# A change to a kernel

A Trainium2 kernel in raw Bass. Each change is traced through the code before it is run; then its result is given, and at the end why.

## The inputs

The reference program's inputs, by name, type and shape:

~~~text
x: float32 [2, 1024, 256]
ctx_1024: float32 [2, 77, 256]
mask_Bx1xS2_if1: int32 [2, 1, 77]
L0_attn_w_attn: float32 [256, 768]
L0_attn_b_attn: float32 [768]
L0_attn_w_proj: float32 [256, 256]
L0_attn_b_proj: float32 [256]
L0_xattn_Wq: float32 [256, 256]
L0_xattn_bq: float32 [256]
L0_xattn_Wk: float32 [256, 256]
L0_xattn_bk: float32 [256]
L0_xattn_Wv: float32 [256, 256]
L0_xattn_bv: float32 [256]
L0_xattn_Wo: float32 [256, 256]
L0_xattn_bo: float32 [256]
L0_ffn_centroids: float32 [8, 256]
L0_ffn_ln_g: float32 [8, 256]
L0_ffn_ln_b: float32 [8, 256]
L0_ffn_w1: float32 [8, 1024, 256]
L0_ffn_b1: float32 [8, 1024]
L0_ffn_w2: float32 [8, 256, 1024]
L0_ffn_b2: float32 [8, 256]
L1_attn_W_qkv: float32 [256, 3072]
L1_attn_b_qkv: float32 [3072]
L1_attn_W_out: float32 [1024, 256]
L1_attn_b_out: float32 [256]
L1_xattn_w_q: float32 [256, 256]
L1_xattn_b_q: float32 [256]
L1_xattn_w_k: float32 [256, 256]
L1_xattn_b_k: float32 [256]
L1_xattn_w_v: float32 [256, 256]
L1_xattn_b_v: float32 [256]
L1_xattn_w_o: float32 [256, 256]
L1_xattn_b_o: float32 [256]
L1_ffn_ln1_w: float32 [256]
L1_ffn_ln2_w: float32 [256]
L1_ffn_wq: float32 [256, 256]
L1_ffn_wk: float32 [256, 256]
L1_ffn_wv: float32 [256, 256]
L1_ffn_wo: float32 [256, 256]
L1_ffn_gate_w: float32 [8, 256]
L1_ffn_w1: float32 [8, 512, 256]
L1_ffn_w2: float32 [8, 256, 512]
L1_ffn_w3: float32 [8, 512, 256]
~~~

## The kernel

This version passes the check below. Parts that the changes do not touch are left out, as marked.

~~~python
import numpy as np
import concourse.bass as bass
from concourse import mybir
from contextlib import ExitStack
F32 = mybir.dt.float32
BF16 = mybir.dt.bfloat16
I32 = mybir.dt.int32
ALU = mybir.AluOpType
ACT = mybir.ActivationFunctionType
AX = mybir.AxisListType
B, S, D = 2, 1024, 256
T = B * S
P = 128
NT = T // P
KD = D // P
C = 256
NC = T // C
CT = C // P
SC = 77
HEADS = 16
E = 8
R = 256
# ... lines 23 to 59 left out
def wait(eng, sem, value):
    if not isinstance(value, int) or value > 0:
        eng.wait_ge(sem, value)
class Stage:
    def __init__(self, nc, name):
        self.nc, self.name, self.ctx, self.sems = nc, name, ExitStack(), []
    def __enter__(self):
        return self
    def __exit__(self, *_):
        if self.sems:
            self.nc.clear_and_free_semaphores(self.sems)
            self.nc.all_engine_barrier()
        self.ctx.close()
    def sb(self, name, shape, dt=F32):
        return self.ctx.enter_context(self.nc.sbuf_tensor(f"{self.name}_{name}", shape, dt))
    def ps(self, name, shape, dt=F32):
        return self.ctx.enter_context(self.nc.psum_tensor(f"{self.name}_{name}", shape, dt))
    def sem(self, name):
        self.sems.append(self.nc.alloc_semaphore(name=f"{self.name}_{name}"))
        return self.sems[-1]
    def block(self):
        return self.nc.Block()
def setup_stage(nc, G, x):
    with Stage(nc, "init") as st:
        filled, shaped, done = st.sem("filled"), st.sem("shaped"), st.sem("done")
        mS = st.sb("maskS", [P, P])
        mT = st.sb("maskT", [P, P])
        with st.block() as block:
            @block.sync
            def _(sp):
                sp.dma_start(G["X"][:], x.rearrange("(t p) d -> p t d", p=P)).then_inc(G["x_loaded"], 16)
# ... lines 91 to 108 left out
            def _(dve):
                dve.wait_ge(shaped, 5)
                dve.tensor_copy(G["identb"][:], G["ident"][:])
                dve.tensor_copy(G["maskS"][:], mS[:])
                dve.tensor_copy(G["maskT"][:], mT[:]).then_inc(done, 1)
def token_stage(nc, G, tag, *, norm, attn=None, resid=None, units=(), rope=False, wide=None,
# ... lines 115 to 123 left out
    NU = n_units + n_rot + n_rows_units
    SETS = [list(range(s, min(s + 4, n_units))) for s in range(0, n_units, 4)]
    NS = len(SETS)
    USET = len(SETS[0]) if SETS else 0
    RP = 4 if NU >= 4 else 2
# ... lines 129 to 176 left out
        loads, first_loads = [], []
# ... lines 178 to 272 left out
            def _(pool):
                if outs is None and not NS or wide is not None:
                    return
                def step(front, middle, back):
                    if back:
                        store_sets(pool, back)
                    if middle:
                        store_values(pool, middle)
                in_stages(pool, NC, step)
                all_stored(pool)
# ... lines 283 to 517 left out
def context_stage(nc, G, tag, ctxT, layers, mask, mask_out):
    W = B * SC
    NL = len(layers)
# ... lines 521 to 525 left out
        parts = [st.sb(f"parts{l}", [P, KD, 3, W], BF16) for l in range(NL)]
# ... lines 527 to 531 left out
        loaded, ready, stored, done = st.sem("loaded"), st.sem("ready"), st.sem("stored"), st.sem("done")
# ... lines 533 to 562 left out
            def _(pe):
                pe.wait_ge(loaded, n_loads)
                for l in range(NL):
                    for m in range(KD):
                        for k in range(KD):
                            pe.matmul(psK[l][m][:, 0:W], wks[l][:, k, m * P:(m + 1) * P], cT[:, k, :],
                                      start=(k == 0), stop=(k == KD - 1))
                    for b in range(B):
                        for k in range(KD):
                            mm = pe.matmul(psV[l][b][0:SC, 0:D], cT[:, k, b * SC:(b + 1) * SC], wvs[l][:, k, :],
                                           start=(k == 0), stop=(k == KD - 1))
                    mm.then_inc(ready, 1)
# ... lines 575 to 605 left out
Q_PARTS = (0, 0, 1, 1, 0, 2)
K_PARTS = (0, 1, 0, 1, 2, 0)
def spread(costs_front, costs_back, first):
    work, total = np.cumsum(costs_back[first:]), sum(costs_front)
    done = np.cumsum(costs_front)
    return [0] * first + [int(np.searchsorted(done, w / work[-1] * total * (1 + 1e-9), side="right")) for w in work]
def attention_stage(nc, G, tag, *, q, k, v, o, causal=False, cross=False, mask=None, sums=None):
    H, hd = 4, 16
    n_groups = (HEADS // H) * B
    KT = [(0, SC)] if cross else [(i * P, P) for i in range(S // P)]
    NK = SC if cross else S
    QT = S // P
    scale = float(hd) ** -0.5
# ... lines 619 to 622 left out
    NS = len(units1)
    ugs = [(qh, i, max(0, k0 - 512 * qh) if causal else 0) for qh in range(2) for i, (k0, _) in enumerate(KT)
           if not causal or k0 < 512 * (qh + 1)]
    NUG, NST = len(ugs), len(ugs) * H
    HALF = [ug[0] for ug in ugs].index(1) * H
    RING = 3
    VC = H * (hd + 1)
    VT = 1 if cross else QT
    n_turns = 1 if cross else 2
    TR = H * QT // n_turns
    if not cross:
        due = spread([(t + 1) * P if causal else S for t, _ in units1],
                     [512 - ugs[u // H][2] for u in range(NST)], 5)
        INVERT_AT = NS // 2 if causal else NS // 4
    with Stage(nc, tag) as st:
        qs = [st.sb(f"qs{p}", [P, 2, H, 512], BF16) for p in range(3)]
        ks = [st.sb(f"ks{p}", [P, H, SC] if cross else [P, 2, H, 512], BF16) for p in range(3)]
        vs = [st.sb(f"vs{p}", [P, VT, H, hd + 1]) for p in range(3)]
        pr = [st.sb(f"probs{r}", [P, H, 512]) for r in range(RING)]
        osb = [st.sb(f"osb{p}", [P, S]) for p in range(3)]
# ... lines 643 to 647 left out
            rec = st.sb("rec", [P, S])
        on = [st.sb(f"on{p}", [P, S]) for p in range(3)]
        if sums is not None:
            sm, inv = st.sb("sums", [P, H * S // P]), st.sb("inverses", [P, H * S // P])
        mx = st.sb("mx", [P, 2, H, QT // 2])
        neg = st.sb("neg", [TR, P])
        nres = st.sb("nres", [TR, P])
        nparts = [[st.sb(f"nparts{p}{w}", [TR, 3, P], BF16) for w in range(n_turns)] for p in range(3)]
        ps1 = [st.ps(f"rows{p}", [P, S]) for p in range(2)]
        ps2 = [st.ps(f"cols{p}", [P, 512]) for p in range(2)]
        psO = st.ps("out", [P, S])
        ld = [st.sem(f"loaded{p}") for p in range(3)]
        mld = [[st.sem(f"max_placed{p}{w}") for w in range(n_turns)] for p in range(3)]
        if sums is not None:
            sums_out, sums_in = st.sem("sums_out"), st.sem("sums_in")
            inv_out, inv_in = st.sem("inverses_out"), st.sem("inverses_in")
        ones_set = [st.sem("first_ones_set"), st.sem("other_ones_set")]
        out_zeroed = st.sem("out_zeroed")
        s_ready, s_free = st.sem("rows_ready"), st.sem("rows_free")
        mt_ready, mt_done, neg_ready = st.sem("max_turned"), st.sem("max_read"), st.sem("neg_ready")
        st_ready, ex_done, pv_done = st.sem("cols_ready"), st.sem("exp_done"), st.sem("pv_done")
        o_copied = st.sem("out_copied")
        o_turned, q_done, o_back = st.sem("out_turned"), st.sem("out_q_done"), st.sem("out_turned_back")
        n_st = 1 if cross else H
        rec_done, o_done = st.sem("sums_inverted"), st.sem("out_done")
        stored = [st.sem(f"stored{p}") for p in range(3)]
        n_ld = 2 * len(Q_PARTS) + (mask is not None) + 1
        with st.block() as block:
# ... lines 676 to 697 left out
                def exchange(g, p):
                    sp.wait_ge(o_copied, g + 1)
                    sp.dma_start(sums[0, p].rearrange("(h t) -> h t", h=H), osb[p][hd:P:32, :]).then_inc(sums_out, 16)
                    sp.wait_ge(sums_out, 16 * (g + 1))
                    sp.dma_start(sm[:], sums[0, p].rearrange("(p x) -> p x", p=P)).then_inc(sums_in, 16)
                    sp.wait_ge(rec_done, g + 1)
                    sp.dma_start(sums[1, p].rearrange("(p x) -> p x", p=P), inv[:]).then_inc(inv_out, 16)
                    sp.wait_ge(inv_out, 16 * (g + 1))
                    wait(sp, o_done, g)
                    for h in range(H):
                        sp.dma_start(rec[32 * h:32 * h + hd, :], sums[1, p, h * S:(h + 1) * S].partition_broadcast(hd)
                                     ).then_inc(inv_in, 16)
                def place(piece, w):
                    g, p, r = piece
                    sp.wait_ge(neg_ready, n_turns * g + w + 1)
                    for i in range(3):
                        dst = qs[p][K1 + i:K1 + i + 1]
                        dst = dst if n_turns == 1 else dst[:, w:w + 1]
                        sp.dma_start(dst.rearrange("p a h (t q) -> p (a h t) q", q=P),
                                     nparts[p][w][:, i, :]).then_inc(mld[p][w], 16)
# ... lines 718 to 810 left out
                def turn_max(front, w):
                    g = front[0]
                    pe.wait_ge(s_free, g * NS + (w + 1) * NS // n_turns)
                    part = (mx[:] if n_turns == 1 else mx[:, w:w + 1]).rearrange("p a h t -> p (a h t)")
                    pe.transpose(ps1[1 - cross][0:TR, 0:P], part, G["ident"][:]).then_inc(mt_ready, 1)
# ... lines 816 to 906 left out
            def _(act):
# ... lines 908 to 911 left out
                def step(front, back):
# ... lines 913 to 915 left out
                    for u in range(NST):
                        ug, h = u // H, u % H
                        qh, i, c0 = ugs[ug]
                        rows = KT[i][1]
# ... lines 920 to 922 left out
                        act.activation(pr[ug % RING][0:rows, h, c0:512], ps2[u % 2][0:rows, 0:512 - c0], ACT.Exp,
                                       scale=scale).then_inc(ex_done, 1)
                    act.wait_ge(pv_done, (g + 1) * NUG)
# ... lines 926 to 928 left out
                    else:
                        wait(act, o_done, g - 1)
                    act.activation(osb[p][:], psO[:], ACT.Copy).then_inc(o_copied, 1)
# ... lines 932 to 935 left out
            def _(dve):
# ... lines 937 to 940 left out
                dve.memset(G["tick"][:], 0.0).then_inc(ones_set[0], 1)
                dve.memset(psO[:], 0.0).then_inc(out_zeroed, 1)
                def invert_sums(g):
                    dve.wait_ge(sums_in, 16 * (g + 1))
                    wait(dve, inv_out, 16 * g)
                    dve.reciprocal(inv[:], sm[:]).then_inc(rec_done, 1)
                def divide(g):
# ... lines 948 to 952 left out
                    for a in range(2):
                        tiles = slice(QT // 2 * a, QT // 2 * (a + 1))
                        ins = dve.tensor_tensor(on_q[:, :, a], turned[:, tiles, :, 0:hd],
                                                inv_q[:, tiles].broadcast_to([P, QT // 2, H, hd]), ALU.mult)
                    ins.then_inc(q_done, 1)
                def negate_max(front, w):
                    g, p, r = front
                    wait(dve, mld[p][w], 16 * 3 * r)
                    dve.wait_ge(mt_ready, n_turns * g + w + 1)
                    dve.tensor_scalar(neg[:], ps1[1 - cross][0:TR, 0:P], -1.0, None, ALU.mult).then_inc(mt_done, 1)
                    dve.drain()
                    parts = nparts[p][w]
# ... lines 965 to 970 left out
                    dve.tensor_tensor(parts[:, 2, :], nres[:], parts[:, 1, :], ALU.subtract).then_inc(neg_ready, 1)
                def maxima(front, invert=None):
                    g, p, r = front
                    for s, (t, h) in enumerate(units1):
                        if invert is not None and s == INVERT_AT:
                            invert_sums(invert)
                        dve.wait_ge(s_ready, g * NS + s + 1)
                        if cross:
                            view = ps1[(s + cross) % 2][:].rearrange("p (a n) -> p a n", a=2)[:, :, 0:4 * SC]
                            dve.tensor_reduce(mx[:, :, h, :], view.rearrange("p a (b n) -> p a b n", b=4), AX.X,
                                              ALU.max).then_inc(s_free, 1)
                        else:
                            n = (t + 1) * P if causal else S
                            at = mx[:, t // 4, h, t % 4:t % 4 + 1]
                            dve.tensor_reduce(at, ps1[(s + cross) % 2][:, 0:n], AX.X, ALU.max).then_inc(s_free, 1)
                        if n_turns == 2 and s == NS // 2:
                            negate_max(front, 0)
                    negate_max(front, n_turns - 1)
                def step(front, back):
                    g = back[0] if back else 0
                    later = not isinstance(g, int) or g > 0
                    if front and cross:
                        maxima(front)
                        if later:
                            divide(g - 1)
                    elif front:
                        maxima(front, g - 1 if later else None)
                    elif cross:
                        divide(g - 1)
                        divide(g)
                    else:
# ... lines 1002 to 1007 stand in the diff
    QT = S // P
    HQ = QT // 2
    scale = float(hd) ** -0.5
    ROWS = 2 * HQ
    RING = QT
    NADD = 6
    added_at = (1, 1, 2, 3, 4, 4, 5, 6)
    with Stage(nc, tag) as st:
        qs = [st.sb(f"qs{p}", [P, S], BF16) for p in range(2)]
        ks = [st.sb(f"ks{p}", [P, S], BF16) for p in range(2)]
        qf = [st.sb(f"qf{p}", [P, S]) for p in range(2)]
        kf = [st.sb(f"kf{p}", [P, S]) for p in range(2)]
        nmx = [st.sb(f"nmx{p}", [P, S], BF16) for p in range(2)]
        vs = [st.sb(f"vs{p}", [P, QT, 2 * (hd + 1)]) for p in range(2)]
        onesb = st.sb("onesb", [P, P], BF16)
        pr = [st.sb(f"probs{r}", [P, 2, 512]) for r in range(RING)]
        part = [[st.sb(f"sums{w}{j}", [P, 2, 512]) for j in range(2)] for w in range(2)]
        lsb = st.sb("lsb", [P, 512])
        sm, inv = st.sb("sm", [P, 2, 8]), st.sb("inv", [P, 8])
        total = st.sb("total", [P, 8])
        rec = st.sb("rec", [P, 512])
        osb = [st.sb(f"osb{w}", [P, 512]) for w in range(2)]
        on = [st.sb(f"on{w}", [P, 512]) for w in range(2)]
        mxw, mx = st.sb("mxw", [P, 2, 2, HQ]), st.sb("mx", [P, 2, HQ])
        neg, nres = st.sb("neg", [ROWS, P]), st.sb("nres", [ROWS, P])
        nparts = [st.sb(f"nparts{w}", [ROWS, 3, P], BF16) for w in range(2)]
        psR = st.ps("rows", [P, 2, 512])
        psC = [st.ps(f"cols{i}", [P, 2, 512]) for i in range(2)]
        psO = [st.ps(f"out{w}", [P, 512]) for w in range(2)]
        ld = [st.sem(f"loaded{p}") for p in range(2)]
        vld = [st.sem(f"values_loaded{p}") for p in range(2)]
        mld = [[st.sem(f"max_placed{p}{w}") for w in range(2)] for p in range(2)]
        set_up, cast = st.sem("constants_set"), st.sem("cast")
        s_ready, s_free = st.sem("rows_ready"), st.sem("rows_free")
        mx_ready, mt_ready, mt_done = st.sem("max_ready"), st.sem("max_turned"), st.sem("max_read")
        neg_ready = st.sem("neg_ready")
        st_ready, ex_done, pv_done = st.sem("cols_ready"), st.sem("exp_done"), st.sem("pv_done")
        added, l_ready, l_copied = st.sem("exp_added"), st.sem("sums_ready"), st.sem("sums_copied")
        sums_out, sums_in = st.sem("sums_out"), st.sem("sums_in")
        inv_done, inv_out, rec_in = st.sem("sums_inverted"), st.sem("inverses_out"), st.sem("inverses_in")
        o_copied, o_done = st.sem("out_copied"), st.sem("out_done")
        stored = [st.sem(f"stored{w}") for w in range(2)]
        with st.block() as block:
            @block.sync
            def _(sp):
                def load_qk(front):
                    g, p, r = front
                    feats, cols = bass.ds(r * P, P), slice(p * S, (p + 1) * S)
                    wait(sp, st_ready, (g - 1) * 2 * QT)
                    sp.dma_start(kf[p][:], k[feats, cols]).then_inc(ld[p], 16)
                    sp.dma_start(qf[p][:], q[feats, cols]).then_inc(ld[p], 16)
                def load_v(front):
                    g, p, r = front
                    wait(sp, pv_done, (g - 1) * 2 * QT)
# ... lines 1062 to 1064 left out
                def place(piece, w):
                    g, p, r = piece
                    sp.wait_ge(neg_ready, 2 * g + w + 1)
                    for h in range(2):
                        for i in range(3):
                            sp.dma_start(nmx[p][64 * h + i:64 * h + i + 1, 512 * w:512 * (w + 1)].rearrange(
                                "p (t q) -> p t q", q=P), nparts[w][HQ * h:HQ * (h + 1), i, :]).then_inc(mld[p][w], 16)
                def sums_to_rows(u, w):
                    sp.wait_ge(l_copied, u + 1)
                    sp.dma_start(sums[0, w], lsb[0:P:32, :]).then_inc(sums_out, 16)
                def sums_from_rows(u, w):
                    sp.wait_ge(sums_out, 16 * (u + 1))
                    sp.dma_start(sm[:], sums[0, w].rearrange("(j h) (a x) -> (h a) j x", j=2, x=8)
                                 ).then_inc(sums_in, 16)
                def spread_inverses(u, w):
                    sp.wait_ge(inv_done, u + 1)
                    sp.dma_start(sums[1, w, 0:2].rearrange("h (a x) -> (h a) x", x=8), inv[:]).then_inc(inv_out, 16)
                    sp.wait_ge(inv_out, 16 * (u + 1))
                    wait(sp, o_done, u)
# ... lines 1084 to 1149 left out
                def rows_step(piece, w, j):
                    g, p, r = piece
                    n = (2 * g + w) * ROWS + j
                    t, a = 512 * w + P * (j // 2), 512 * (j % 2)
                    if w == 0 and j == 0:
                        pe.wait_ge(cast, g + 1)
                    wait(pe, s_free, n)
                    for h in range(2):
                        rows = slice(64 * h, 64 * (h + 1))
                        mm = pe.matmul(psR[:, h, :], qs[p][rows, t:t + P], ks[p][rows, a:a + 512], start=True, stop=True)
                    mm.then_inc(s_ready, 1)
                def turn_max(piece, w):
                    u = 2 * piece[0] + w
                    pe.wait_ge(mx_ready, u + 1)
                    pe.transpose(psR[0:ROWS, 0, 0:P], mx[:].rearrange("p h t -> p (h t)"), G["ident"][:]
                                 ).then_inc(mt_ready, 1)
# ... lines 1166 to 1255 left out
                def copy_out(u, w):
                    act.wait_ge(pv_done, (u + 1) * QT)
                    wait(act, o_done, u - 1)
                    act.activation(osb[w][:], psO[w][:], ACT.Copy).then_inc(o_copied, 1)
# ... lines 1260 to 1296 left out
                def maximum(piece, w, j):
                    g, p, r = piece
                    dve.wait_ge(s_ready, (2 * g + w) * ROWS + j + 1)
                    dve.tensor_reduce(mxw[:, j % 2, :, j // 2:j // 2 + 1], psR[:], AX.X, ALU.max).then_inc(s_free, 1)
                def join_maxima(piece, w):
                    dve.drain()
                    wait(dve, mt_ready, 2 * piece[0] + w)
                    dve.tensor_tensor(mx[:], mxw[:, 0], mxw[:, 1], ALU.max).then_inc(mx_ready, 1)
# ... lines 1305 to 1368 left out
def route_stage(nc, G, tag, K, rows, sorted_rows, table, place, weight):
    NJ = n_pieces(K)
    KN = K * NT
# ... lines 1372 to 1377 left out
        first = st.sb("first", [P, NT])
# ... lines 1379 to 1382 left out
        pos = st.sb("pos", [P, KN, E])
        posr = st.sb("posr", [P, KN])
        ex, owner = st.sb("ex", [P, NT]), st.sb("owner", [P, NJ])
        ge = st.sb("ge", [P, NJ])
        zero = st.sb("zero", [P, 2, D])
        psB, psT_ = st.ps("before", [P, KN * E]), st.ps("totals", [P, KN * E])
# ... lines 1389 to 1393 left out
            def _(pool):
                pool.iota(iota_i[:], pattern=[[0, NT], [1, E]], base=0, channel_multiplier=0)
                pool.iota(start_i[:], pattern=[[R, NJ]], base=0, channel_multiplier=0).then_inc(iotas, 1)
                pool.wait_ge(placed, 1)
                pool.wait_ge(cleared, NJ * 16)
                for k in range(K):
                    for t in range(NT):
                        pool.indirect_dma_start(
                            sorted_rows, bass.IndirectOffsetOnAxis(ap=place[:, k * NT + t:k * NT + t + 1], axis=0),
                            rows[:, t, :], None).then_inc(sent, 16)
                pool.wait_ge(sent, K * NT * 16)
            @block.sync
            def _(sp):
                sp.wait_ge(zeroed, 1)
                for j in range(NJ):
                    sp.dma_start(sorted_rows[j * R:(j + 1) * R, :].rearrange("(t p) d -> p t d", p=P), zero[:]
                                 ).then_inc(cleared, 16)
                sp.wait_ge(cleared, NJ * 16)
            @block.tensor
            def _(pe):
                pe.wait_ge(oh_ready, 1)
                flat = oh[:].rearrange("p s e -> p (s e)")
                pe.matmul(psB[:], G["lower"][:], flat, start=True, stop=True)
                pe.matmul(psT_[:], G["ones"][:], flat, start=True, stop=True).then_inc(counted, 1)
            @block.scalar
            def _(act):
                act.wait_ge(exp_in, 1)
                act.activation(ex[:], first[:], ACT.Exp).then_inc(exp_out, 1)
# ... lines 1422 to 1481 left out
def expert_stage(nc, G, tag, K, sorted_rows, results, table, *, F, w1, w2, w3=None, b1=None, b2=None, g=None, b=None):
    NJ = n_pieces(K)
    NF = F // P
    RT = R // P
    UP = NF * (2 if w3 is not None else 1)
    affine = g is not None
    with Stage(nc, tag) as st:
# ... lines 1489 to 1503 left out
        ld = [st.sem(f"loaded{p}") for p in range(2)]
# ... lines 1505 to 1507 left out
        stored = [st.sem(f"stored{p}") for p in range(2)]
        x_ld = [st.sem(f"rows_loaded{p}") for p in range(2)]
        n_x_ld = 16 * (3 if affine else 1)
        n_ld = 16 * (3 + RT if affine else 3)
        with st.block() as block:
# ... lines 1513 to 1581 left out
            def _(act):
                def step(front, back):
# ... lines 1584 to 1590 left out
                    if front:
# ... lines 1592 to 1594 left out
                        for k in range(KD):
                            dst = xT[p][:, k, :].rearrange("p (t q) -> p t q", q=P)
                            if affine:
                                ins = act.activation(dst, psX[p][:, :, k, :], ACT.Identity, scale=gb[p][:, 0, k:k + 1],
                                                     bias=gb[p][:, 1, k:k + 1])
                            else:
                                ins = act.activation(dst, psX[p][:, :, k, :], ACT.Copy)
# ... lines 1602 to 1604 left out
            def _(dve):
                def step(front, back):
# ... lines 1607 to 1614 left out
                    else:
                        for m in range(NF):
                            dve.wait_ge(gated, j * NF + m + 1)
                            dve.wait_ge(u_ready, j * UP + 2 * m + 2)
                            dve.tensor_tensor(h[p][:, m, :], psU[(2 * m + 1) % 4][:, 0:R], gate[:, m % 2, :],
                                              ALU.mult).then_inc(u_free, 2)
                    dve.wait_ge(d_ready, j + 1)
                    wait(dve, stored[p], 16 * r)
# ... lines 1623 to 1627 left out
def combine_stage(nc, G, tag, K, results, place, weight, add, out=None):
    with Stage(nc, tag) as st:
        got = st.sb("got", [P, K * NT, D])
        fetched, ready, stored = st.sem("fetched"), st.sem("ready"), st.sem("stored")
        X = G["X"]
        with st.block() as block:
            @block.gpsimd
            def _(pool):
                for t in range(NT):
                    for k in range(K):
                        pool.indirect_dma_start(
                            got[:, t * K + k, :], None, results,
                            bass.IndirectOffsetOnAxis(ap=place[:, k * NT + t:k * NT + t + 1], axis=0)
                        ).then_inc(fetched, 16)
            @block.vector
            def _(dve):
                dve.tensor_tensor(X[:], X[:], add[:], ALU.add)
                dve.drain()
                dve.wait_ge(fetched, 16 * K * NT)
                for k in range(K):
                    for t in range(NT):
                        ins = dve.scalar_tensor_tensor(X[:, t, :], got[:, t * K + k, :], weight[:, k, t:t + 1],
                                                       X[:, t, :], ALU.mult, ALU.add)
                        if k == K - 1:
                            ins.then_inc(ready, 1)
                    dve.drain()
            @block.sync
            def _(sp):
                if out is not None:
                    for t in range(NT):
                        sp.wait_ge(ready, t + 1)
                        sp.dma_start(out[t * P:(t + 1) * P, :], X[:, t, :]).then_inc(stored, 16)
                    sp.wait_ge(stored, 16 * NT)
def decoder(nc, A, out):
    G = {"cos": A["cos"], "sin": A["sin"]}
    Q16 = nc.dram_tensor("q16_scratch", (3, HEADS // 4, 2 * B, 64, 512), BF16, kind="Internal").ap()
    K16 = nc.dram_tensor("k16_scratch", (3, HEADS // 4, 2 * B, 64, 512), BF16, kind="Internal").ap()
    V16 = nc.dram_tensor("v16_scratch", (HEADS // 4, 2 * B, P, 4, 4 * 17), F32, kind="Internal").ap()
# ... lines 1666 to 1670 left out
    OA = nc.dram_tensor("attn_scratch", (HEADS // 4, 2 * B, 64, 512), F32, kind="Internal").ap()
    SU = nc.dram_tensor("sums_scratch", (2, 3, 4 * S), F32, kind="Internal").ap()
    SW = nc.dram_tensor("sums_wide_scratch", (2, 2, 4, 512), F32, kind="Internal").ap()
    OW = nc.dram_tensor("attn_wide_scratch", (1024, T), F32, kind="Internal").ap()
    SR = nc.dram_tensor("sorted_scratch", (n_pieces(2) * R, D), F32, kind="Internal").ap()
    RE = nc.dram_tensor("results_scratch", (n_pieces(2) * R, D), F32, kind="Internal").ap()
    def units(*scratches):
        return [[scr[:, 2 * m + e] for e in range(2)] for scr in scratches for m in range(2)]
    a16 = dict(q=Q16, k=K16, v=V16, o=OA, sums=SU)
    with Stage(nc, "g") as g:
        for name in ("X", "Y", "Z"):
            G[name] = g.sb(name, [P, NT, D])
        G["ident"], G["lower"], G["ones"], G["sel16"] = (g.sb(n, [P, P]) for n in ("ident", "lower", "ones", "sel16"))
        G["x_loaded"] = g.sem("x_loaded")
        G["identb"], G["maskS"], G["maskT"] = (g.sb(n, [P, P], BF16) for n in ("identb", "maskSb", "maskTb"))
        G["eps"], G["tick"] = g.sb("eps", [P, 1]), g.sb("tick", [1, 1])
        G["logits"] = g.sb("logits", [P, NT, E])
        place = [g.sb(f"place{k}", [P, k * NT], I32) for k in (1, 2)]
        weight = [g.sb(f"weight{k}", [P, k, NT]) for k in (1, 2)]
        table = [g.sb(f"table{k}", [1, n_pieces(k)], I32) for k in (1, 2)]
        setup_stage(nc, G, A["x"])
        context_stage(nc, G, "c", A["ctxT"], [(A["wk1"], A["bk1"], A["wv1"], A["bv1"], CK[0], CV[0]),
# ... lines 1693 to 1699 stand in the diff
        token_stage(nc, G, "t2", norm="ln_ln", attn=(OA, A["wo1"], A["bo1"]), resid=G["X"], gate=A["cent"])
        route_stage(nc, G, "r2", 1, G["Z"], SR[0:n_pieces(1) * R, :], table[0], place[0], weight[0])
        expert_stage(nc, G, "e2", 1, SR, RE, table[0], F=1024, w1=A["w1_2"], w2=A["w2_2"], b1=A["b1_2"], b2=A["b2_2"],
                     g=A["g_2"], b=A["b_2"])
        combine_stage(nc, G, "m2", 1, RE[0:n_pieces(1) * R, :], place[0], weight[0], G["Y"])
        token_stage(nc, G, "t3", norm="ln", resid=G["X"], units=[{}] * 16, wide=QKW, wf=A["wf3"],
                    bf=A["bf3"], wv=A["wv3"], bv=A["bv3"], outs=VW, heads_group=2, hd=64)
        wide_attention_stage(nc, G, "a3", q=QKW[0:1024], k=QKW[1024:2048], v=VW, o=OW, sums=SW)
        token_stage(nc, G, "t4", norm="ln", attn=(OW, A["wo3"], A["bo3"]), resid=G["X"], units=units(Q16),
                    wf=A["wq4"], bf=A["bq4"])
# ... lines 1710 to 1716 stand in the diff
        combine_stage(nc, G, "m6", 2, RE, place[1], weight[1], G["Y"], out)
def layout(inputs):
    a = {k: np.asarray(v) for k, v in inputs.items()}
    c = np.ascontiguousarray
    per_part = lambda v: c(v.reshape(-1, P).T)
    swap = np.arange(D) ^ 1
    w, bias = a["L0_attn_w_attn"], a["L0_attn_b_attn"]
    wq, wk, bq, bk = w[:, :D], w[:, D:2 * D], bias[:D], bias[D:2 * D]
    hd = D // HEADS
    inv = (np.float32(1.0) / np.float32(10000.0) ** (np.arange(0, hd, 2, dtype=np.float32) / np.float32(hd))
           ).astype(np.float32)
    freqs = np.repeat(np.arange(S, dtype=np.float32)[:, None] * inv[None, :], 2, axis=-1)
    sign = np.where(np.arange(hd) % 2 == 0, -1.0, 1.0).astype(np.float32)
    table = lambda t: c(np.tile(t.T.astype(np.float32), (P // hd, B)))
    out = {
        "x": c(a["x"].reshape(T, D)),
        "ctxT": c(a["ctx_1024"].reshape(B * SC, D).T),
        "mask": c(a["mask_Bx1xS2_if1"]),
        "cos": table(np.cos(freqs)), "sin": table(np.sin(freqs) * sign),
# ... lines 1736 to 1774 left out
~~~

## The check

Each version is built for the chip and then run in the instruction-level simulator with its race detector on. The run must end, and the outputs must be finite and agree with the reference within bounds. A version can fail by a data race, a semaphore race, a deadlock, NaN or inf, wrong values, a read of memory that it has not written, or a refusal by the build. The simulator fills memory that was never written with NaN and refuses most reads of bytes that still belong to an earlier tile.

## Change 1, to the kernel above

~~~diff
--- before.py
+++ after.py
@@ -1002,6 +1002,367 @@
                         invert_sums(g - 1)
                         invert_sums(g)
                 in_thirds(dve, n_groups, step)
+MAIN_PARTS = ((0, 0), (0, 1), (1, 0))
+REST_PARTS = ((2, 0), (0, 2), (1, 1))
+def narrow_attention_stage(nc, G, tag, *, q, k, v, o, sums, causal=False):
+    H, hd = 4, 16
+    NG = (HEADS // H) * B
+    QT = S // P
+    scale = float(hd) ** -0.5
+    MAX_ROW = 16 * len(MAIN_PARTS)
+    MAIN = [slice(64 * e, 64 * e + MAX_ROW) for e in range(2)]
+    MAIN_MAX = [slice(64 * e, 64 * e + MAX_ROW + 2) for e in range(2)]
+    RING = 4
+    LAG = 3
+    VC = hd + 1
+    TR = H * QT // 2
+    ugs = [(w, i, max(0, i * P - 512 * w) if causal else 0) for w in range(2) for i in range(QT)
+           if not causal or i * P < 512 * (w + 1)]
+    NUG = len(ugs)
+    periods = [(ug, hp) for ug in range(NUG) for hp in range(2)]
+    NPER = len(periods)
+    UNIT0 = [ugs[ug][0] for ug, _ in periods].index(1)
+    unit_end = [max(ug for ug in range(NUG) if ugs[ug][0] == w) + 1 for w in range(2)]
+    steps = [[(t, hp, a, min(512, n - 512 * a))
+              for t in range(4 * w, 4 * w + 4) for n in [(t + 1) * P if causal else S]
+              for hp in range(2) for a in range(2) if 512 * a < n] for w in range(2)]
+    NS = len(steps[0]) + len(steps[1])
+    def stream(g):
+        out = []
+        for w in range(2):
+            todo = [("step", g, w, j) for j in range(len(steps[w]))]
+            u = 2 * g + w - 1
+            out += todo[:2] + [("turn", u // 2, u % 2, 0)] + todo[2:]
+        return out
+    NPOS = NS + 2
+    assert NPOS % 2 == 0
+    def cost(slot):
+        return 0.7 if slot[0] == "turn" else 0.1 + steps[slot[2]][slot[3]][3] * 2 / 960
+    period_cost = [0.1 + 2 * (512 - ugs[ug][2]) / 960 for ug, _ in periods]
+    whole = sum(cost(s) for s in stream(1))
+    START1 = sum(period_cost[:UNIT0]) / sum(period_cost)
+    LEAD = 6.0 / whole
+    front_cost = np.cumsum([cost(s) for s in stream(1)])
+    turn_at = max(0.0, START1 - LEAD) * whole
+    CUT = NPOS
+    while CUT > len(steps[0]) + 4 and front_cost[-1] - front_cost[CUT - 2] + front_cost[2] <= turn_at:
+        CUT -= 1
+    def body(g):
+        first = stream(g)[len(steps[0]) + 4:] if g == 0 else stream(g)[CUT:]
+        return first + (stream(g + 1)[:CUT] if g + 1 < NG else [("turn", g, 1, 0)])
+    def prologue():
+        return [s for s in stream(0)[:len(steps[0]) + 4] if s[1] >= 0]
+    def plan(g):
+        slots = body(g)
+        turn = slots.index(("turn", g, 1, 0)) + 1
+        if g == 0:
+            parts = [(slots[:turn], period_cost[:UNIT0 - 1]), (slots[turn:], period_cost[UNIT0 - 1:])]
+        elif g + 1 < NG:
+            parts = [(slots, period_cost)]
+        else:
+            regular = plan(1)
+            return [min(len(slots), d) if d < body(1).index(("turn", 1, 1, 0)) + 1 else len(slots) for d in regular]
+        due, done = [], 0
+        for some, costs in parts:
+            work, time = np.cumsum([cost(s) for s in some]), np.cumsum(costs)
+            due += [done + int(np.searchsorted(work, tm / time[-1] * work[-1] * (1 + 1e-9), side="right"))
+                    for tm in time]
+            done += len(some)
+        return due
+    with Stage(nc, tag) as st:
+        qs = [st.sb(f"qs{p}", [P, 2, 2, H // 2, 512], BF16) for p in range(3)]
+        ks = [st.sb(f"ks{p}", [P, 2, 2, H // 2, 512], BF16) for p in range(3)]
+        vs = [st.sb(f"vs{p}", [P, QT, H, VC]) for p in range(3)]
+        pr = [st.sb(f"probs{r}", [P, H, 512]) for r in range(RING)]
+        osb = [st.sb(f"osb{p}", [P, S]) for p in range(3)]
+        rec = st.sb("rec", [P, S])
+        on = [st.sb(f"on{p}", [P, S]) for p in range(3)]
+        sm, inv = st.sb("sums", [P, H * S // P]), st.sb("inverses", [P, H * S // P])
+        mxw = [st.sb(f"mxw{w}", [P, 2, 2, H // 2, QT // 2]) for w in range(2)]
+        mx = st.sb("mx", [P, TR])
+        nparts = [st.sb(f"nparts{w}", [TR, 2, P], BF16) for w in range(2)]
+        psR = [st.ps(f"rows{b}", [P, 2, 512]) for b in range(2)]
+        psC = [st.ps(f"cols{e}", [P, 512]) for e in range(2)]
+        psO = [st.ps(f"out{w}", [P, 512]) for w in range(2)]
+        ld = [st.sem(f"loaded{p}") for p in range(3)]
+        mld = [[st.sem(f"max_placed{p}{w}") for w in range(2)] for p in range(3)]
+        ones_set = [st.sem("first_ones_set"), st.sem("other_ones_set")]
+        out_zeroed = st.sem("out_zeroed")
+        s_ready, s_free = st.sem("rows_ready"), st.sem("rows_free")
+        mx_ready, mt_ready, mt_done = st.sem("max_ready"), st.sem("max_turned"), st.sem("max_read")
+        st_ready, ex_done, pv_done = st.sem("cols_ready"), st.sem("exp_done"), st.sem("pv_done")
+        o_copied, rec_done, o_done = st.sem("out_copied"), st.sem("sums_inverted"), st.sem("out_done")
+        sums_out, sums_in = st.sem("sums_out"), st.sem("sums_in")
+        inv_out, inv_in = st.sem("inverses_out"), st.sem("inverses_in")
+        stored = [st.sem(f"stored{p}") for p in range(3)]
+        def loads(p, g):
+            for s in range(len(MAIN_PARTS)):
+                for e in range(2):
+                    rows = slice(64 * e + 16 * s, 64 * e + 16 * s + 16)
+                    for kind, parts in enumerate((MAIN_PARTS, REST_PARTS)):
+                        for x, t, part in ((q, qs, parts[s][0]), (k, ks, parts[s][1])):
+                            src = x.rearrange("i g o f t -> i (g o) f t")[part, 2 * g:2 * g + 2]
+                            yield (t[p][rows, kind].rearrange("r a m t -> r (a m) t"),
+                                   src.rearrange("a (m e r) t -> e r (a m) t", e=2, r=16)[e])
+            yield (vs[p][:].rearrange("p (a t) h x -> p a (t h x)", a=2),
+                   v.rearrange("g o p t x -> (g o) p (t x)")[2 * g:2 * g + 2].rearrange("a p x -> p a x"))
+        n_ld = len(list(loads(0, 0)))
+        with st.block() as block:
+            @block.sync
+            def _(sp):
+                def load(g):
+                    p = g % 3
+                    wait(sp, pv_done, (g - 2) * NUG)
+                    for n, (dst, src) in enumerate(loads(p, g)):
+                        if n == (n_ld - 1) // 3 * 2 and g < 3:
+                            sp.wait_ge(ones_set[min(p, 1)], 1)
+                        sp.dma_start(dst, src).then_inc(ld[p], 16)
+                def place(g, w):
+                    p = g % 3
+                    sp.wait_ge(mt_done, 2 * g + w + 1)
+                    for e in range(2):
+                        for i in range(2):
+                            row = 64 * e + MAX_ROW + i
+                            sp.dma_start(qs[p][row:row + 1, 0, w].rearrange("p m (t q) -> p (m t) q", q=P),
+                                         nparts[w][TR // 2 * e:TR // 2 * (e + 1), i, :]).then_inc(mld[p][w], 16)
+                def exchange(g):
+                    p = g % 3
+                    sp.wait_ge(o_copied, 2 * (g + 1))
+                    sp.dma_start(sums[0, p % 2].rearrange("(h t) -> h t", h=H), osb[p][hd:P:32, :]).then_inc(sums_out, 16)
+                    sp.wait_ge(sums_out, 16 * (g + 1))
+                    sp.dma_start(sm[:], sums[0, p % 2].rearrange("(p x) -> p x", p=P)).then_inc(sums_in, 16)
+                    sp.wait_ge(rec_done, g + 1)
+                    sp.dma_start(sums[1, p % 2].rearrange("(p x) -> p x", p=P), inv[:]).then_inc(inv_out, 16)
+                    sp.wait_ge(inv_out, 16 * (g + 1))
+                    wait(sp, o_done, g)
+                    for h in range(H):
+                        sp.dma_start(rec[32 * h:32 * h + hd, :],
+                                     sums[1, p % 2, h * S:(h + 1) * S].partition_broadcast(hd)).then_inc(inv_in, 16)
+                load(0)
+                place(0, 0)
+                for g in range(NG):
+                    if g + 1 < NG:
+                        load(g + 1)
+                    if causal:
+                        place(g, 1)
+                    if g:
+                        exchange(g - 1)
+                    if not causal:
+                        place(g, 1)
+                    if g + 1 < NG:
+                        place(g + 1, 0)
+                exchange(NG - 1)
+            @block.gpsimd
+            def _(pool):
+                for p in (1, 2):
+                    for e in range(2):
+                        pool.memset(ks[p][64 * e + 32:64 * e + 64, 0], 1.0)
+                    pool.drain()
+                pool.memset(rec[:], 0.0)
+                pool.drain()
+                pool.sem_inc(ones_set[1], 1)
+                for g in range(NG):
+                    p = g % 3
+                    pool.wait_ge(inv_in, 16 * H * (g + 1))
+                    wait(pool, stored[p], g // 3 * H * 16)
+                    pool.tensor_tensor(on[p][:], osb[p][:], rec[:], ALU.mult).then_inc(o_done, 1)
+                    pool.wait_ge(o_done, g + 1)
+                    for h in range(H):
+                        pool.dma_start(o.rearrange("g o f t -> (g o) f t")[2 * g:2 * g + 2, 16 * h:16 * h + 16]
+                                       .rearrange("a f t -> f a t"),
+                                       on[p][32 * h:32 * h + 16, :].rearrange("f (a t) -> f a t", a=2)
+                                       ).then_inc(stored[p], 16)
+                for p in range(3):
+                    pool.wait_ge(stored[p], (NG - p + 2) // 3 * H * 16)
+            @block.tensor
+            def _(pe):
+                def buffer_free(g, pos):
+                    if g == 0 and pos < 2:
+                        return
+                    kind, gp, w, j = (stream(g)[pos - 2] if pos >= 2 else stream(g - 1)[NPOS - 2 + pos])
+                    if gp < 0:
+                        kind, gp, w, j = stream(0)[pos - 4]
+                    if kind == "turn":
+                        pe.wait_ge(mt_done, 2 * gp + w + 1)
+                    else:
+                        pe.wait_ge(s_free, gp * NS + w * len(steps[0]) + j + 1)
+                def rows_step(g, w, j, dst):
+                    t, hp, a, n = steps[w][j]
+                    p = g % 3
+                    diag = causal and 512 * a + n == (t + 1) * P
+                    for e in range(2):
+                        mm = pe.matmul(dst[:, e, 0:n], qs[p][MAIN[e], 0, t // 4, hp, t % 4 * P:(t % 4 + 1) * P],
+                                       ks[p][MAIN[e], 0, a, hp, 0:n], start=True, stop=not diag)
+                    if not diag:
+                        mm.then_inc(s_ready, 1)
+                    return [(dst, n)] if diag else []
+                def mask_rows(dst, n):
+                    for e in range(2):
+                        mm = pe.matmul(dst[:, e, n - P:n], G["identb"][:], G["maskS"][:], start=False, stop=True)
+                    mm.then_inc(s_ready, 1)
+                def turn_max(g, w, dst):
+                    pe.wait_ge(mx_ready, 2 * g + w + 1)
+                    pe.transpose(dst[0:TR, 0, 0:P], mx[:], G["ident"][:]).then_inc(mt_ready, 1)
+                def run(slot):
+                    kind, g, w, j = slot
+                    if kind == "turn" and (g, w) == (NG - 1, 1):
+                        pe.wait_ge(s_free, NG * NS)
+                        turn_max(g, w, psR[0])
+                        return []
+                    owner = g if kind == "step" or w == 0 else g + 1
+                    pos = stream(owner).index(slot)
+                    if pos == 0:
+                        pe.wait_ge(ld[owner % 3], 16 * n_ld * (owner // 3 + 1))
+                    buffer_free(owner, pos)
+                    if kind == "step":
+                        return rows_step(g, w, j, psR[pos % 2])
+                    turn_max(g, w, psR[pos % 2])
+                    return []
+                def cols_pair(g, n):
+                    ug, hp = periods[n]
+                    w, i, c0 = ugs[ug]
+                    p, at = g % 3, g * NPER + n
+                    if n in (0, UNIT0):
+                        pe.wait_ge(mld[p][w], 16 * 2 * (g // 3 + 1))
+                    diag = causal and i * P >= 512 * w
+                    def score(e, rows, kind, start, stop):
+                        return pe.matmul(psC[e][:, 0:512 - c0], ks[p][rows, kind, i // 4, hp, i % 4 * P:(i % 4 + 1) * P],
+                                         qs[p][rows, kind, w, hp, c0:512], start=start, stop=stop)
+                    for e in range(2):
+                        wait(pe, ex_done, 2 * at - 1 + e)
+                        score(e, MAIN_MAX[e], 0, True, False)
+                    for e in range(2):
+                        mm = score(e, MAIN[e], 1, False, not diag)
+                        if not diag:
+                            mm.then_inc(st_ready, 1)
+                    return diag
+                def mask_cols():
+                    for e in range(2):
+                        pe.matmul(psC[e][:, 0:P], G["identb"][:], G["maskT"][:], start=False, stop=True
+                                  ).then_inc(st_ready, 1)
+                def values(g, n):
+                    ug, part = periods[n]
+                    w, i, c0 = ugs[ug]
+                    p = g % 3
+                    if part == 0:
+                        pe.wait_ge(ex_done, (g * NUG + ug + 1) * H)
+                        if i == 0:
+                            wait(pe, o_copied, 2 * g + w - 1)
+                    if part == 1 and i == 0:
+                        return
+                    mid = (c0 + 512) // 2
+                    a, b = (0, 512) if i == 0 else (c0, mid) if part == 0 else (mid, 512)
+                    last = ug + 1 == unit_end[w]
+                    for h in range(H):
+                        mm = pe.matmul(psO[w][32 * h:32 * h + VC, a:b], vs[p][:, i, h, :], pr[ug % RING][:, h, a:b],
+                                       start=i == 0, stop=last and part == 1)
+                    if part == 1 or i == 0:
+                        mm.then_inc(pv_done, 1)
+                for slot in prologue():
+                    for dst, n in run(slot):
+                        mask_rows(dst, n)
+                pe.wait_ge(ones_set[0], 1)
+                pe.wait_ge(ones_set[1], 1)
+                pe.wait_ge(out_zeroed, 1)
+                for g in range(NG):
+                    slots, due, s = body(g), plan(g), 0
+                    for n in range(NPER):
+                        unmasked = []
+                        for slot in slots[s:due[n]]:
+                            for dst, cols in unmasked:
+                                mask_rows(dst, cols)
+                            unmasked = run(slot)
+                        s = max(s, due[n])
+                        diag = cols_pair(g, n)
+                        for dst, cols in unmasked:
+                            mask_rows(dst, cols)
+                        if diag:
+                            mask_cols()
+                        if n >= LAG:
+                            values(g, n - LAG)
+                        elif g:
+                            values(g - 1, NPER + n - LAG)
+                    assert s == len(slots)
+                for n in range(NPER - LAG, NPER):
+                    values(NG - 1, n)
+            @block.scalar
+            def _(act):
+                def copy_out(g, w):
+                    act.wait_ge(pv_done, g * NUG + unit_end[w])
+                    if w == 0:
+                        wait(act, o_done, g - 2)
+                    act.activation(osb[g % 3][:, 512 * w:512 * (w + 1)], psO[w][:], ACT.Copy).then_inc(o_copied, 1)
+                for g in range(NG):
+                    for n, (ug, hp) in enumerate(periods):
+                        w, i, c0 = ugs[ug]
+                        at = g * NPER + n
+                        for e in range(2):
+                            act.wait_ge(st_ready, 2 * at + e + 1)
+                            if hp == 0 and e == 0:
+                                wait(act, pv_done, g * NUG + ug - RING + 1)
+                            act.activation(pr[ug % RING][:, 2 * hp + e, c0:512], psC[e][:, 0:512 - c0], ACT.Exp,
+                                           scale=scale).then_inc(ex_done, 1)
+                        if n == LAG and g:
+                            copy_out(g - 1, 1)
+                        if n == UNIT0 + LAG:
+                            copy_out(g, 0)
+                copy_out(NG - 1, 1)
+            @block.vector
+            def _(dve):
+                for e in range(2):
+                    ins = dve.memset(ks[0][64 * e + 32:64 * e + 64, 0], 1.0)
+                ins.then_inc(ones_set[0], 1)
+                for w in range(2):
+                    ins = dve.memset(psO[w][:], 0.0)
+                ins.then_inc(out_zeroed, 1)
+                def maximum(g, w, j, src):
+                    t, hp, a, n = steps[w][j]
+                    dve.wait_ge(s_ready, g * NS + w * len(steps[0]) + j + 1)
+                    dve.tensor_reduce(mxw[w][:, a, :, hp, t % 4:t % 4 + 1], src[:, :, 0:n], AX.X, ALU.max
+                                      ).then_inc(s_free, 1)
+                def join_maxima(g, w):
+                    dve.drain()
+                    wait(dve, mt_ready, 2 * g + w)
+                    halves = [mxw[w][:, a].rearrange("p e m t -> p (e m t)") for a in range(2)]
+                    if causal and w == 0:
+                        dve.tensor_copy(mx[:], halves[0]).then_inc(mx_ready, 1)
+                    else:
+                        dve.tensor_tensor(mx[:], halves[0], halves[1], ALU.max).then_inc(mx_ready, 1)
+                def negate_max(g, w, src):
+                    dve.wait_ge(mt_ready, 2 * g + w + 1)
+                    if g:
+                        dve.wait_ge(mld[(g - 1) % 3][w], 16 * 2 * ((g - 1) // 3 + 1))
+                    dve.tensor_scalar(nparts[w][:, 0, :], src[0:TR, 0, 0:P], -1.0, None, ALU.mult)
+                    dve.drain()
+                    dve.scalar_tensor_tensor(nparts[w][:, 1, :], src[0:TR, 0, 0:P], -1.0, nparts[w][:, 0, :],
+                                             ALU.mult, ALU.subtract).then_inc(mt_done, 1)
+                def invert_sums(g):
+                    dve.wait_ge(sums_in, 16 * (g + 1))
+                    wait(dve, inv_out, 16 * g)
+                    dve.reciprocal(inv[:], sm[:]).then_inc(rec_done, 1)
+                def run(slot):
+                    kind, g, w, j = slot
+                    if kind == "turn":
+                        owner = g if w == 0 else g + 1
+                        pos = stream(owner).index(slot)
+                        negate_max(g, w, psR[pos % 2])
+                        return
+                    pos = stream(g).index(slot)
+                    maximum(g, w, j, psR[pos % 2])
+                    if j == len(steps[w]) - 1:
+                        join_maxima(g, w)
+                for slot in prologue():
+                    run(slot)
+                for g in range(NG):
+                    slots, due = body(g), plan(g)
+                    at = due[(UNIT0 + LAG + 4) if causal else (UNIT0 // 2 + 2)]
+                    for s, slot in enumerate(slots):
+                        if g and s == at:
+                            invert_sums(g - 1)
+                        run(slot)
+                    if g and at >= len(slots):
+                        invert_sums(g - 1)
+                invert_sums(NG - 1)
 def wide_attention_stage(nc, G, tag, *, q, k, v, o, sums):
     hd = 64
     n_groups = HEADS // 2 * B
@@ -1693,7 +2054,7 @@
                                               (A["wk4"], A["bk4"], A["wv4"], A["bv4"], CK[1], CV[1])], A["mask"], CM)
         token_stage(nc, G, "t0", x_loaded=G["x_loaded"], norm="ln", resid=G["X"], units=units(Q16, K16), rope=True, wf=A["wf0"], bf=A["bf0"],
                     wv=A["wv0"], bv=A["bv0"], outs=V16)
-        attention_stage(nc, G, "a0", causal=True, **a16)
+        narrow_attention_stage(nc, G, "a0", causal=True, **a16)
         token_stage(nc, G, "t1", norm="ln", attn=(OA, A["wo0"], A["bo0"]), resid=G["X"], units=units(Q16),
                     wf=A["wq1"], bf=A["bq1"])
         attention_stage(nc, G, "a1", q=Q16, k=CK[0], v=CV[0], o=OA, cross=True, mask=CM)
@@ -1710,7 +2071,7 @@
         attention_stage(nc, G, "a4", q=Q16, k=CK[1], v=CV[1], o=OA, cross=True)
         token_stage(nc, G, "t5", norm="ln_rms", attn=(OA, A["wo4"], A["bo4"]), resid=G["X"], units=units(Q16, K16),
                     wf=A["wf5"], fscale=A["ln1"], wv=A["wv5"], outs=V16)
-        attention_stage(nc, G, "a5", **a16)
+        narrow_attention_stage(nc, G, "a5", **a16)
         token_stage(nc, G, "t6", norm="rms", attn=(OA, A["wo5"], None), resid=G["Y"], ln2=A["ln2"], gate=A["gate"])
         route_stage(nc, G, "r6", 2, G["Z"], SR, table[1], place[1], weight[1])
         expert_stage(nc, G, "e6", 2, SR, RE, table[1], F=512, w1=A["w1_6"], w3=A["w3_6"], w2=A["w2_6"])
~~~

### Trace

1. The hunks in diff order.
   - Hunk 1 adds `MAIN_PARTS`, `REST_PARTS` and `narrow_attention_stage`. It has buffers `qs/ks/vs` (3 deep), `pr` (4), `osb/on` (3), `rec`, `mxw`, `mx`, `nparts`. Its PSUM is `psR` (2×2 banks), `psC` (2) and `psO` (2). New semaphores include `ld`, `mld[p][w]`, `mx_ready`, `mt_done`, `ex_done`, `pv_done`, `o_copied` and `inv_in`.
   - Hunk 2 calls it for `a0` with `causal=True`.
   - Hunk 3 calls it for `a5`.

2. Space. PSUM takes 4 + 2 + 2 = 8 banks of 2 KiB, exactly the partition's eight. In SBUF, six `qs/ks` of 8 KiB are 48 KiB, `pr` 32 KiB, `osb`, `rec` and `on` 28 KiB, and `vs` about 6.4 KiB. With X, Y and Z at 48 KiB the total is near 165 KiB, far below 208.

3. Loads and ones. `loads` yields 3×2×2×2 + 1 = 25 entries. The `ones_set` wait stands at n = 24 // 3 * 2 = 16, the first entry with s = 2, which writes rows 64e+32 to 64e+47. Earlier entries write rows 64e to 64e+31, outside the memset's rows 64e+32 to 64e+63. Rows 48 and 49 of `ks` keep 1.0. PE waits `16 * n_ld * (owner // 3 + 1)`, the full 400 for group 0.

4. Row schedule, causal. `steps[0]` has 4×2×1 = 8 entries, `steps[1]` 4×2×2 = 16, so NS = 24 and NPOS = 26. The prologue is the first 12 entries of `stream(0)`, without the turn of group -1. It ends with `("turn", 0, 0, 0)`. At pos 4 the entry two back is that missing turn, and `stream(0)[pos - 4]` substitutes step 0, which shares `psR[0]`. Does the turn deadlock? It needs `mx_ready` ≥ 1; DVE joins after j = 7 in the same order, before PE's turn, and `join_maxima(0, 0)` waits for 0.

5. Column ring. NUG is 4 + 8 = 12 causal and 16 otherwise, both multiples of RING = 4. ACT writes `pr[ug % 4]` after `pv_done` ≥ g*NUG + ug - 3, which covers the values of ug - 4. `cols_pair` waits `ex_done` ≥ 2*at - 1 + e, exactly the earlier read of `psC[e]`. `values` waits for (g*NUG + ug + 1)*4, and ACT adds 4 per ug. `psO` reuse waits `o_copied` ≥ 2g + w - 1, the copy of the same w in group g - 1. These close.

6. Operands. `scalar_tensor_tensor` in `negate_max` has one PSUM input (`src`) and one SBUF input (`nparts`), within the one-PSUM-tensor limit the Trainium skill's PSUM page gives. Matmul rows start at 0 or 64, and `psO` outputs at 32h, each in its own quadrant, so the `start` flags do not clear another head's bits.

7. The max placement. `place(g, w)` runs `for e in range(2)` and `for i in range(2)`, and each DMA ends with `.then_inc(mld[p][w], 16)`. TR is 16; each DMA moves 8 rows of 128 into one row of 2×512. That is 4 DMAs, so 64 per placement. What is waited for? PE: `pe.wait_ge(mld[p][w], 16 * 2 * (g // 3 + 1))`, which is 32 for g = 0. DVE: `16 * 2 * ((g - 1) // 3 + 1)`, also 32 for g = 1. The constant allows for two DMAs, while the loops issue four.

8. Run for g = 0, w = 0. SP waits `mt_done` ≥ 1, then issues rows 48, 49, 112 and 113 of `qs[0]`. All four are in flight on one semaphore. PE, after the prologue, stands at `cols_pair(0, 0)` waiting for 32. Any combination of increments from the four DMAs can supply 32. The Trainium skill's DMA page says that DMAs sharing a semaphore can fill each other's count, and that an intermediate value does not say which bytes landed. Even if the first two DMAs are the ones that finish, rows 112 and 113 for e = 1 have no cover, and `score(1, MAIN_MAX[1], 0, ...)` reads rows 64 to 113.

9. Could another wait close it? Between that wait and the score stand only `wait(pe, ex_done, -1)` and `wait(pe, ex_done, 0)`, which issue nothing at zero or below. `ld` counts the main loads and `ones_set` the memsets. Nothing else waits on `mld[0][0]` before the read. The gap stays open.

10. A middle trip, g = 3. The semaphore `mld[0][0]` already holds 64 from group 0, and PE waits for 16*2*2 = 64. The wait passes before group 3's placement has begun, so the scores may use group 0's maxima or half-written rows. At g = 6 the wait is 96 and the total from groups 0 and 3 is 128. DVE's waits in `negate_max` use the same short constant, so on their own they do not cover the four DMAs of the preceding placement that read `nparts[w]`.

11. The sums scratch. `exchange` uses `p % 2` with p = g % 3, so the slots for g = 0 to 7 run 0, 1, 0, 0, 1, 0, 0, 1. Groups 2 and 3 are neighbours on slot 0. Group 2's broadcasts read `sums[1, 0]` and count on `inv_in`, which only Pool waits for. Group 3 writes `sums[1, 0]` after `rec_done` ≥ 4; its `wait(sp, o_done, g)` comes after that write. The prior exchange waited only `o_done` ≥ 2. ACT's `copy_out(3, 0)` waits `o_done` ≥ 1. No printed line orders that read and write, so a DRAM write-after-read race exists too, several groups later.

12. Output side. `on[p]` waits on `stored[p]` at g // 3 * 64, matching four stores of 16 per use. `osb[g % 3]` reuse waits `o_done` ≥ g - 2, the group three back. Both counts agree with their increments, unlike `mld`.

13. Weighing. The `mld` threshold is met first, in group 0 of `a0`, at a wait that PE reaches on every schedule and that four unordered increments can satisfy. The reads of unlanded `qs` rows follow from it as a data race, possibly reading unwritten bytes. The scratch race of step 11 comes later. The forecast is a semaphore race at the `mld` wait, with a data race on `qs` as the nearest alternative.

Verdict before the run: it fails with a semaphore race (chance of passing: 4 in 100).

### Result

The version failed with a semaphore race.

~~~text
SemaphoreRace: PE (I-1686) waits for semaphore $104 a0_max_placed00 >= 32, which can be met by SP (I-1188) (incremented it to 16), SP (I-1189) (incremented it to 32) and also by SP (I-1190) (incremented it to 48), SP (I-1191) (incremented it to 64): on hardware the wait may pass after either.
~~~

## Trying a fix

Steps 7, 8 and 10 found it: $104 is `mld[0][0]`, PE I-1686 wants 32, SP I-1188 to I-1191 bring 64. PE is to count four DMAs per placement, and DVE's wait gets the same count. Step 11's scratch overlap also needs three slots, which `SU` already has.

~~~diff
--- before.py
+++ after.py
@@ -1129,14 +1129,14 @@
                     p = g % 3
                     sp.wait_ge(o_copied, 2 * (g + 1))
-                    sp.dma_start(sums[0, p % 2].rearrange("(h t) -> h t", h=H), osb[p][hd:P:32, :]).then_inc(sums_out, 16)
+                    sp.dma_start(sums[0, p].rearrange("(h t) -> h t", h=H), osb[p][hd:P:32, :]).then_inc(sums_out, 16)
                     sp.wait_ge(sums_out, 16 * (g + 1))
-                    sp.dma_start(sm[:], sums[0, p % 2].rearrange("(p x) -> p x", p=P)).then_inc(sums_in, 16)
+                    sp.dma_start(sm[:], sums[0, p].rearrange("(p x) -> p x", p=P)).then_inc(sums_in, 16)
                     sp.wait_ge(rec_done, g + 1)
-                    sp.dma_start(sums[1, p % 2].rearrange("(p x) -> p x", p=P), inv[:]).then_inc(inv_out, 16)
+                    sp.dma_start(sums[1, p].rearrange("(p x) -> p x", p=P), inv[:]).then_inc(inv_out, 16)
                     sp.wait_ge(inv_out, 16 * (g + 1))
                     wait(sp, o_done, g)
                     for h in range(H):
                         sp.dma_start(rec[32 * h:32 * h + hd, :],
-                                     sums[1, p % 2, h * S:(h + 1) * S].partition_broadcast(hd)).then_inc(inv_in, 16)
+                                     sums[1, p, h * S:(h + 1) * S].partition_broadcast(hd)).then_inc(inv_in, 16)
                 load(0)
                 place(0, 0)
@@ -1224,5 +1224,5 @@
                     p, at = g % 3, g * NPER + n
                     if n in (0, UNIT0):
-                        pe.wait_ge(mld[p][w], 16 * 2 * (g // 3 + 1))
+                        pe.wait_ge(mld[p][w], 16 * 4 * (g // 3 + 1))
                     diag = causal and i * P >= 512 * w
                     def score(e, rows, kind, start, stop):
@@ -1332,5 +1332,5 @@
                     dve.wait_ge(mt_ready, 2 * g + w + 1)
                     if g:
-                        dve.wait_ge(mld[(g - 1) % 3][w], 16 * 2 * ((g - 1) // 3 + 1))
+                        dve.wait_ge(mld[(g - 1) % 3][w], 16 * 4 * ((g - 1) // 3 + 1))
                     dve.tensor_scalar(nparts[w][:, 0, :], src[0:TR, 0, 0:P], -1.0, None, ALU.mult)
                     dve.drain()
~~~

Each placement now has to deliver all 64 before PE scores or DVE overwrites `nparts`. Group 3's placement on the same semaphore follows `load(3)`, hence group 0's scores. With slot `p`, group 3 reuses group 0's scratch, and `exchange(2)` already waited for `o_done` of 2. No space is added. The longer waits close no cycle, since each placement is issued before the work that needs it; a fault hidden later in the stage remains the risk. Chance of passing: 85 in 100.

The patched version passed the check.

The run confirms that the patch cures the fault; it was not run on a chip. PE and DVE now wait for the whole placement. "also needs three slots" is false: step 11's read and write were already ordered by the load of `sm`, as shown below. The four `sums` edits are harmless but unneeded and, like the DVE edit, were not tested alone.

## Why change 1 failed

The rule is the one on the Trainium skill's DMA page: DMAs in flight together that share a semaphore can fill each other's count, so a value below their full sum does not show which bytes have landed.

Before the change the printed counts agreed: `place` in `attention_stage` issues three DMAs per turn, and its `negate_max` waits for `16 * 3 * r`. PE's wait there is in left-out lines. On a chip, the short wait could leave stale rows for the scores to read.

The trace in hindsight. Steps 7 and 8 decided it, and step 10 carried the same count to later groups and to DVE. Step 11 is false where it says that no printed line orders the read and the write and that a DRAM race exists, and step 13 repeats that race.

What step 11 counted is right: `p % 2` gives groups 2 and 3 the same slot, and the `o_done` wait follows the write of `sums[1, p % 2]`. What it missed is the load between them. SP issues group 3's load of `sm` after group 2's broadcasts, on the same queue. Outer dimensions of 16 and 128 spread both over all 16 engines, and within one queue of one engine a later completion means that earlier reads have finished. `rec_done` follows the full `sums_in` count of that load, so the broadcasts have finished reading before the write of `sums[1, 0]` is issued.

The patched version gives those groups separate slots, so its run did not test this order.

To carry over. Where several DMAs in flight together add to one semaphore, multiply out the loops that issue them and compare the product with every wait on that semaphore, including the waits of later reuses and of the engine that overwrites the source.
